# A change to a kernel

A Trainium2 kernel in raw Bass. Each change is traced through the code before it is run; then its result is given, and at the end why.

## The inputs

From the reference program:

~~~python
kernel_name = 'mk_hybrid_d1_jaxref_r8_fc9cd8'
~~~

The reference program's inputs, by name, type and shape:

~~~text
L0_attn_a_x: float32 [1, 1024, 256]
L0_attn_a_wq: float32 [2048, 256]
L0_attn_a_wk: float32 [512, 256]
L0_attn_a_wv: float32 [512, 256]
L0_attn_a_wo: float32 [256, 2048]
L0_attn_b_in_proj_w: float32 [1156, 256]
L0_attn_b_conv_w: float32 [640, 4]
L0_attn_b_conv_b: float32 [640]
L0_attn_b_dt_bias: float32 [4]
L0_attn_b_A_log: float32 [4]
L0_attn_b_D: float32 [4]
L0_attn_b_norm_w: float32 [512]
L0_attn_b_out_proj_w: float32 [256, 512]
L0_ffn_gate_w: float32 [8, 256]
L0_ffn_w_up: float32 [704, 256]
L0_ffn_w_gate: float32 [704, 256]
L0_ffn_w_down: float32 [256, 704]
L0_ffn_up_A: float32 [8, 16, 256]
L0_ffn_up_B: float32 [8, 704, 16]
L0_ffn_gate_A: float32 [8, 16, 256]
L0_ffn_gate_B: float32 [8, 704, 16]
L0_ffn_down_A: float32 [8, 16, 704]
L0_ffn_down_B: float32 [8, 256, 16]
~~~

## The kernel

This version passes the check below. Parts that the changes do not touch are left out, as marked.

~~~python
from contextlib import ExitStack
import numpy as np
import concourse.bass as bass
from concourse import mybir
F32 = mybir.dt.float32
F32R = mybir.dt.float32r
BF16 = mybir.dt.bfloat16
U16 = mybir.dt.uint16
U32 = mybir.dt.uint32
ALU = mybir.AluOpType
ACT = mybir.ActivationFunctionType
AX = mybir.AxisListType
P = 128
T = 1024
# ... lines 15 to 17 left out
HALF = T // 2
HT = NT // 2
HI, LO = 0, 1
# ... lines 21 to 23 left out
HEADS, KV, HD = 16, 4, 128
GROUP = HEADS // KV
SINK, WINDOW = 4, 32
QB, NB_Q = 30, 3
QT_LEN = QB * NB_Q
KB_WIN = QB + WINDOW
KBLK = SINK + KB_WIN
# ... lines 31 to 47 left out
ALPHA = 2.0
SLOTS = 2
INNER, NH, STATE, CONV = 512, 4, 64, 4
CB = 6
# ... lines 52 to 56 left out
PR_CW, PR_CB, PR_NW, PR_D, PR_DTB, PR_AL, PR_GW = 0, 24, 30, 34, 38, 42, 46
# ... lines 58 to 61 left out
PR_END = PR_WR + NT + SLOTS
# ... lines 63 to 77 left out
def build(nc, ins, out, phases=4):
    ctx = ExitStack()
    with ctx:
# ... lines 81 to 88 left out
        def at(name, shape, dt, offset):
            return nc.alloc_sbuf_tensor_at(name, shape, dt, offset=offset)
# ... lines 91 to 96 left out
        par = keep("params", [P, PR_END], F32)
# ... lines 98 to 110 left out
        A_PR = A_KW + -(-(W_SLOTS * NB_Q * KBLK * 4) // 32) * 32
        A_W = A_PR + -(-(3 * NB_Q * KBLK * 4) // 32) * 32 + 1056
        A_Q = A_W + 32768
# ... lines 114 to 122 left out
        PS = ctx.enter_context(nc.psum_tensor("psum", [P, 8, 512], F32))
        def bank(i):
            return PS[:, i, :]
        xT = at("xT_hl", [P, 2, KB, T], F32R, A_X)
        xn_in_xT = at("xn", [P, 2, KB, T], F32, A_X)
        def f32(ap):
            return ap.bitcast(F32)
# ... lines 130 to 146 left out
        def layer_norm(x_ready, xt_free, banks, banks_free):
# ... lines 148 to 151 left out
            def need(e, name, n):
                e.wait_ge(LN[name], turn * LN_EVENTS[name] + n)
# ... lines 154 to 183 left out
            def hi_act(e, h):
                for k in range(KB):
                    need(e, "tr", KB * h + k + 1)
                    e.activation(xT[:, HI, k, HALF * h:HALF * h + HALF], bank(banks[h][k]),
                                 ACT.Copy).then_inc(LN["hi"], 1)
            def lo_dve(e, h):
                need(e, "tr", KB * (h + 1))
                for k in range(KB):
                    need(e, "hi", 2 * h + k + 1)
                    seg = slice(HALF * h, HALF * h + HALF)
                    e.tensor_tensor(xT[:, LO, k, seg], bank(banks[h][k]), f32(xT[:, HI, k, seg]),
                                    ALU.subtract).then_inc(LN["lo"], 1)
# ... lines 196 to 210 left out
        def attention():
# ... lines 212 to 287 left out
            def sync(e):
                for n, name in enumerate(loads):
# ... lines 290 to 297 left out
                    if n == 3:
                        e.dma_start(cb_bits[:, :], ins["cb"]).then_inc(s_cb, 16)
                        e.dma_start(par[:, :], ins["par"]).then_inc(s_par, 16)
                        e.dma_start(cf[:, P:], ins["cf"][:, P:]).then_inc(s_par, 16)
            def w_hi(e, n):
                e.wait_ge(s_raw[n % 4], 16 * (n // 4 + 1))
                weight_free(e, n)
                e.activation(part(n, HI), raw[:, n % 4, :], ACT.Copy).then_inc(s_wh, 1)
            def w_lo(e, n):
                e.wait_ge(s_wh, n + 2)
                e.tensor_tensor(part(n, LO), raw[:, n % 4, :], f32(part(n, HI)), ALU.subtract).then_inc(s_wl, 1)
            wk_raw = raw[:, 0, :].rearrange("p (k n) -> p k n", k=KB)
            def wk_hi(e, pair):
                e.wait_ge(s_raw[0], 16)
                seg = slice(pair * 2 * HD, (pair + 1) * 2 * HD)
                e.activation(wk_hl[:, HI, :, seg], wk_raw[:, :, seg], ACT.Copy).then_inc(s_wh, 1)
            def wk_lo(e, pair):
                e.wait_ge(s_wh, pair + 1)
                seg = slice(pair * 2 * HD, (pair + 1) * 2 * HD)
                e.tensor_tensor(wk_hl[:, LO, :, seg], wk_raw[:, :, seg], f32(wk_hl[:, HI, :, seg]),
                                ALU.subtract).then_inc(s_wl if pair else s_wk, 1)
# ... lines 319 to 330 left out
            def pe(e):
# ... lines 332 to 354 left out
                def queries(n):
                    g, h = n // (2 * GROUP), n % GROUP
                    half = n // GROUP % 2
# ... lines 358 to 366 left out
                def scores(u):
# ... lines 368 to 372 left out
                    e.wait_ge(s_qt, g * 2 * GROUP + (GROUP if Q0[j] + QN[j] <= HALF else 2 * GROUP))
# ... lines 374 to 455 left out
            def act(e):
# ... lines 457 to 463 left out
                for k in range(KB):
                    gather(e, lambda o, i: e.activation(o, i, ACT.Copy), HI, k).then_inc(s_xg, 1)
                ln["ready"](e)
                for k in range(KB):
                    gather(e, lambda o, i: e.activation(o, i, ACT.Copy), LO, k).then_inc(s_xg, 1)
                def q_evac(n):
                    h, half, g = n % GROUP, n // GROUP % 2, n // (2 * GROUP)
# ... lines 471 to 475 left out
                    e.activation(qT[:, HALF * half:HALF * half + HALF, h], bank(7 if n == Q_PAIR else 6), ACT.Copy,
                                 scale=float(HD) ** -0.5).then_inc(s_qt, 1)
# ... lines 478 to 489 left out
                for j in range(NJ):
                    e.wait_ge(s_v, j + 1)
                    e.activation(v_hl[0:NK[j], HI, j, :], bank(4 + j % 2)[0:NK[j], :], ACT.Copy).then_inc(s_vhi, 1)
# ... lines 493 to 499 left out
                e.activation(gw_parts[:, :, HI, :], par[:, PR_GW:PR_CS].rearrange("p (k n) -> p k n", k=KB),
                             ACT.Copy).then_inc(s_gwh, 1)
                def pT_hi(u):
# ... lines 503 to 506 left out
                    e.activation(pT_hl[0:nk, u % 2, HI, 0:n], bank(2 + u % 2)[0:nk, 0:n], ACT.Copy).then_inc(s_phi, 1)
                def oT_hi(u):
# ... lines 509 to 514 left out
                    e.activation(out_view(oT_hl[:, HI], j), out_psum(u, j), ACT.Copy).then_inc(s_ohi, 1)
# ... lines 516 to 528 left out
            def dve(e):
                def keys_out(g, h):
                    e.wait_ge(s_k, KV * h + g + 1)
                    e.tensor_copy(kT[:, g, HALF * h:HALF * h + HALF], bank(4 * (1 - h) + g)).then_inc(s_kev, 1)
# ... lines 533 to 558 left out
                def row_max(u):
# ... lines 560 to 569 left out
                    e.tensor_tensor(masked, bank(u % 2)[0:rows, 0:n].rearrange("p (n k) -> p n k", n=parts),
                                    (cb[0:rows, B_M0:B_M1] if j == 0 else cb[0:rows, B_M1:B_END])
                                    .rearrange("p (n k) -> p n k", n=parts), ALU.add).then_inc(s_mask, 1)
# ... lines 573 to 576 left out
                for j in range(NJ):
# ... lines 578 to 580 left out
                    e.tensor_tensor(v_hl[0:NK[j], LO, j, :], bank(4 + j % 2)[0:NK[j], :],
                                    f32(v_hl[0:NK[j], HI, j, :]), ALU.subtract).then_inc(s_vlo, 1)
# ... lines 583 to 585 left out
                e.tensor_tensor(gw_parts[:, :, LO, :], par[:, PR_GW:PR_CS].rearrange("p (k n) -> p k n", k=KB),
                                f32(gw_parts[:, :, HI, :]), ALU.subtract).then_inc(s_gwl, 1)
                def pT_lo(u):
                    n, nk = GROUP * QN[units[u][1]], NK[units[u][1]]
                    e.wait_ge(s_phi, u + 1)
                    e.tensor_tensor(pT_hl[0:nk, u % 2, LO, 0:n], bank(2 + u % 2)[0:nk, 0:n],
                                    f32(pT_hl[0:nk, u % 2, HI, 0:n]), ALU.subtract).then_inc(s_plo, 1)
                def oT_lo(u):
                    g, j = units[u]
                    e.wait_ge(s_ohi, u + 1)
                    e.tensor_tensor(out_view(oT_hl[:, LO], j), out_psum(u, j), f32(out_view(oT_hl[:, HI], j)),
                                    ALU.subtract).then_inc(s_olo, 1)
                def add(n):
# ... lines 599 to 601 left out
                    e.tensor_tensor(x[:, n % NT, :], bank(7)[:, 0:D], x[:, n % NT, :], ALU.add).then_inc(s_add, 1)
# ... lines 603 to 631 left out
            def pool(e):
# ... lines 633 to 641 left out
                def normalise(u):
# ... lines 643 to 645 left out
                    if units[u][1] == 0:
                        e.tensor_tensor(p, p, spread(r, P), ALU.mult).then_inc(s_nrm, 1)
# ... lines 648 to 653 left out
                    e.tensor_tensor(z[:, :, 0:SINK], p[:, :, 0:SINK], spread(r, SINK), ALU.mult).then_inc(s_nrm, 1)
# ... lines 655 to 688 left out
        NPIECE = len(F_CUTS) - 1
        s_fraw = [sem(f"ffn_raw{n}") for n in range(NPIECE)]
        s_fwh, s_fwl, s_fwx = sem("ffn_w_hi"), sem("ffn_w_lo"), sem("ffn_w_stacked")
        F_NEAR = F_CUTS[4]
        f_near = at("ffn_w_raw", [P, F_NEAR], F32, A_W)
        f_far = at("ffn_w_raw_far", [P, F_END - F_NEAR], F32, A_Q + 16384)
# ... lines 695 to 701 stand in the diff
        FS = {n: sem(f"ffn_{n}") for n in F_EVENTS}
        TOP_DVE = {n: i + 1 for i, n in enumerate(("mt", "gm", "dg", "nmc", "rs", "wt", "wlo"))}
        TOP_PE = {n: i + 1 for i, n in enumerate(("mtT", "nm", "sum", "wT"))}
        def ffn(tag, first, before):
            um_hl = at(f"{tag}_um", [P, 2, SLOTS, 2, 2, HALF], F32R, A_Q)
            wb = at(f"{tag}_wb", [P, SLOTS, T], F32, A_Q + 32768)
            mT = at(f"{tag}_mT", [P, 3, T], BF16, A_Q + 40960)
            hot = at(f"{tag}_hot", [P, SLOTS, NT, P], BF16, A_Q + 47104)
            U_CH = A_Q + 51200
            us_hl = at(f"{tag}_us", [P, 2, 2, 2, HALF], F32R, U_CH + 8192)
            assert U_CH + 24576 <= 229344
            ch_hl = at(f"{tag}_ch_hl", [P, 2, SLOTS, 2, HALF], F32R, A_W)
            mix_hl = at(f"{tag}_mix_hl", [P, 2, 2, HALF], F32R, A_W + 16384)
            sil = at(f"{tag}_sil", [P, SLOTS, HALF], F32, A_W + 24576)
            tt = at(f"{tag}_t", [P, SLOTS, HALF], F32, A_W + 28672)
# ... lines 717 to 723 stand in the diff
            slot_rows = at(f"{tag}_slot_rows", [P, SLOTS, P], F32R, A_W + 17408)
            wr_rhs = at(f"{tag}_weight_rows_rhs", [P, 2, HT, P], F32R, A_W + 20480)
            lg = small[:, 0:64]
            m8 = small[:, 64:128].rearrange("p (t k) -> p t k", k=8)
            idx = small[:, 128:192].bitcast(U32)
            idxf = lg.rearrange("p (t k) -> p t k", k=8)
# ... lines 730 to 733 left out
            def need(e, name, n):
                e.wait_ge(FS[name], turn * F_EVENTS[name] + n)
# ... lines 736 to 741 left out
            def upA(which, w, k):
                o = (F_UPA, F_GTA)[which] + k * P
# ... lines 744 to 751 left out
            def w_hi(e, n):
                e.wait_ge(s_fraw[n], 16)
                e.activation(w_hl[:, HI, piece(n)], raw(n), ACT.Copy).then_inc(s_fwh, 1)
            def w_lo(e, n):
                e.wait_ge(s_fwh, n + 1)
                e.tensor_tensor(w_hl[:, LO, piece(n)], raw(n), f32(w_hl[:, HI, piece(n)]),
                                ALU.subtract).then_inc(s_fwl, 1)
            def half(h):
                return slice(HALF * h, HALF * h + HALF)
# ... lines 761 to 787 left out
            def top(e, h):
                seg = slice(32 * h, 32 * h + 32)
                need(e, "lgr", h + 1)
                e.tensor_reduce(lg[:, seg].rearrange("p (t n) -> p t n", t=HT),
                                bank((1, 6)[h])[:, 0:HT * GW_K].rearrange("p (t w n) -> p t n w", t=HT, w=2),
                                AX.X, ALU.add).then_inc(FS["lgc"], 1)
# ... lines 794 to 818 left out
            LORA_COLS = (slice(0, HALF // 2), slice(HALF // 2, HALF))
# ... lines 820 to 858 left out
            def pe(e):
# ... lines 860 to 881 left out
                for s in range(SLOTS):
# ... lines 883 to 891 left out
                need(e, "ex", SLOTS)
# ... lines 893 to 897 left out
                second(0)
                weigh(0)
                def down(i):
                    h, b = i // HB, ORDER[i]
                    opens, closes = i % HB == 0, i % HB == HB - 1
                    if i == 0:
# ... lines 904 to 910 stand in the diff
                            if s == 0:
                                e.wait_ge(s_fwx, 1)
                            need(e, "cx", 2 * h + s + 1)
                            for w in (HI, LO):
                                m = e.matmul(bank(6 + s), blk(HI, b, FB_DA, ER), ch_hl[:, i % 2, s, w, :],
                                             start=False, stop=closes and w == LO)
# ... lines 917 to 919 left out
                        if closes:
                            m.then_inc(FS["da"], 1)
# ... lines 922 to 924 left out
                    for t in range(HT):
                        if h == 1 and opens and t % 2 == 0:
                            need(e, "add", t // 2 + 1)
                        if i in PACKED:
                            for w in (HI, LO):
# ... lines 930 to 970 left out
            def act(e):
                def split(*pieces):
                    if first:
                        for n in pieces:
                            w_hi(e, n)
                def a_hi(h, parts=(0, 1)):
                    for which in parts:
                        need(e, "u", 2 * h + which + 1)
                        e.activation(us_hl[:, h, which, HI, :], bank(4 + which), ACT.Copy,
                                     scale=ALPHA).then_inc(FS["uhi"], 1)
                def mask_out(h, s):
                    need(e, "mk", 2 * h + s + 1)
                    e.activation(mT[:, s, half(h)], bank(MASK_BANK[h][s]), ACT.Copy).then_inc(FS[("mk0", "mk1")[s]], 1)
# ... lines 984 to 990 left out
                e.activation(lgT[:, :], bank(6)[0:GW_K, :], ACT.Copy).then_inc(FS["lgt"], 1)
# ... lines 992 to 1002 left out
                def silu(i, s):
                    need(e, "ab"[s], i + 1)
                    if i >= 1:
                        need(e, f"t{s}", i)
                    packed = i in PACKED
                    rows, at_rows = (slice(0, REST), slice(REST, P)) if packed else (slice(0, P), slice(0, P))
                    e.activation(sil[at_rows, s, :], bank(i % 2)[rows, :], ACT.Silu).then_inc(FS[f"sil{s}"], 1)
# ... lines 1010 to 1012 left out
                e.activation(wr, bank(7)[:, 2 * P:3 * P], ACT.Copy).then_inc(FS["wrh"], 1)
                silu(0, 0)
                need(e, "top_dve", TOP_DVE["wlo"])
                for t in range(HT):
                    m = e.activation(wr_rhs[:, 0, t, :], f32(wr), ACT.Copy, scale=par[:, WR_HALF + t:WR_HALF + t + 1])
                m.then_inc(FS["wr0"], 1)
                def weights_out(h):
                    for s in range(SLOTS):
                        need(e, "wb", 2 * h + s + 1)
                        e.activation(wb[:, s, half(h)], bank(wb_bank(h, s)), ACT.Copy).then_inc(FS["wbc"], 1)
                silu(0, 1)
                weights_out(0)
                def hi_slot(i, s):
# ... lines 1026 to 1028 left out
                    e.activation(ch_hl[:, i % 2, s, HI, :], ch[:, i % 2, s, :], ACT.Copy).then_inc(FS["chh"], 1)
                def hi_parts(i):
# ... lines 1031 to 1035 left out
                    if i == 0:
                        weights_out(1)
                    need(e, "mix", i + 1)
                    e.activation(mix_hl[:, i % 2, HI, :], mix[:, i % 2, :], ACT.Copy).then_inc(FS["mxh"], 1)
                def lora_hi(h):
                    for n, cols in enumerate(LORA_COLS):
# ... lines 1042 to 1048 stand in the diff
                    if i == MASK_STEP + 1:
                        mask_out(1, 0)
                    if 1 <= i < N:
                        silu(i, 0)
                    if i == 1:
                        split(4)
                    if i >= 2:
                        silu(i - 1, 1)
# ... lines 1057 to 1062 left out
                    if i == 1:
                        split(5)
                    if i == 2:
                        split(6, 7)
                    if i == MASK_STEP and first:
                        e.wait_ge(s_fwl, HB + 1)
                        stacked = slice(F_BLK + (HB - 1) * FB + FB_DN, F_BLK + HB * FB)
                        e.activation(w_hl[0:REST, HI, stacked], f32(w_hl[0:REST, LO, stacked]),
                                     ACT.Copy).then_inc(s_fwx, 1)
# ... lines 1072 to 1079 left out
            def dve(e):
                def split(*pieces):
                    if first:
                        for n in pieces:
                            w_lo(e, n)
# ... lines 1085 to 1090 left out
                def a_lo(h, parts=(0, 1)):
                    for which in parts:
                        need(e, "uhi", 2 * h + which + 1)
                        e.scalar_tensor_tensor(out=us_hl[:, h, which, LO, :], in0=bank(4 + which), scalar=ALPHA,
                                               in1=f32(us_hl[:, h, which, HI, :]), op0=ALU.mult,
                                               op1=ALU.subtract).then_inc(FS["ulo"], 1)
                def mask_diff(h):
                    need(e, "mk0", h + 1)
                    need(e, "mk1", h + 1)
                    e.tensor_tensor(mT[:, 2, half(h)], mT[:, 1, half(h)], mT[:, 0, half(h)],
                                    ALU.subtract).then_inc(FS["mk2"], 1)
                def gated(i, s):
# ... lines 1103 to 1107 left out
                    e.tensor_tensor(tt[rows, s, :], to_bank(i, 1)[rows, :], sil[rows, s, :],
                                    ALU.mult).then_inc(FS[f"t{s}"], 1)
                def masked(h, *parts):
                    for n in parts:
                        s, which, w = n // 4, n // 2 % 2, n % 2
# ... lines 1113 to 1117 left out
                        e.tensor_tensor(um_hl[:, h, s, which, w, :], f32(us_hl[:, h, which, w, :]),
                                        mT[:, (0, 2)[s], half(h)], ALU.mult).then_inc(FS["um"], 1)
# ... lines 1120 to 1135 left out
                e.tensor_scalar(DG, ident[0:2, 0:2], GM, None, ALU.mult).then_inc(FS["top_dve"], 1)
# ... lines 1137 to 1146 left out
                e.tensor_tensor(w_rep.rearrange("p (q k t) -> p q k t", q=copies, k=SLOTS),
                                EX.rearrange("p (o k) t -> p o k t", o=1).broadcast_to(wide),
                                RS.rearrange("p (o k u) -> p o k u", o=1, u=1).broadcast_to(wide),
                                ALU.mult).then_inc(FS["top_dve"], 1)
                masked(0, 4, 5)
                need(e, "wrh", 1)
                e.scalar_tensor_tensor(out=wr, in0=f32(wr), scalar=par[:, CS_LO:CS_LO + 1], in1=bank(7)[:, 2 * P:3 * P],
                                       op0=ALU.mult, op1=ALU.add).then_inc(FS["top_dve"], 1)
# ... lines 1155 to 1158 left out
                def slot(i, s):
# ... lines 1160 to 1169 left out
                    if i - 2 in PACKED:
                        need(e, "cx", 2 * PACKED.index(i - 2) + s + 1)
                    e.tensor_tensor(ch[:, i % 2, s, :], tt[:, s, :], wb[:, s, half(h)], ALU.mult).then_inc(FS[f"ch{s}"], 1)
                def mixed(i):
                    for s in range(SLOTS):
# ... lines 1175 to 1177 left out
                    if i - 2 in PACKED:
                        need(e, "mx", PACKED.index(i - 2) + 1)
                    e.tensor_tensor(mix[:, i % 2, :], ch[:, i % 2, 0, :], ch[:, i % 2, 1, :], ALU.add).then_inc(FS["mix"], 1)
                def lo_slot(i, s):
                    need(e, "chh", 2 * i + s + 1)
                    rows = slice(REST, P) if i in PACKED else slice(0, P)
                    e.tensor_tensor(ch_hl[rows, i % 2, s, LO, :], ch[rows, i % 2, s, :],
                                    f32(ch_hl[rows, i % 2, s, HI, :]), ALU.subtract).then_inc(FS["chl"], 1)
                def lo_parts(i):
                    if i < N - 1:
                        lo_slot(i, 0)
                    lo_slot(i, 1)
                    need(e, "mxh", i + 1)
                    rows = slice(REST, P) if i in PACKED else slice(0, P)
                    e.tensor_tensor(mix_hl[rows, i % 2, LO, :], mix[rows, i % 2, :],
                                    f32(mix_hl[rows, i % 2, HI, :]), ALU.subtract).then_inc(FS["mxl"], 1)
# ... lines 1194 to 1212 stand in the diff
                        t = HT * h + 2 * b
                        e.tensor_tensor(x[:, t:t + 2, :], bank(4 + b).rearrange("p (t n) -> p t n", t=2),
                                        x[:, t:t + 2, :], ALU.add).then_inc(FS["add"], 1)
                for i in range(N + 1):
                    if i == HB + 2:
                        lora_mask(0)
# ... lines 1219 to 1233 left out
                    if i == HB + 2:
                        add(0, 0)
                        gated(i - 1, 1)
                        add(0, 1)
# ... lines 1238 to 1266 left out
            def pool(e):
# ... lines 1268 to 1276 left out
                def stacked_rows(h):
# ... lines 1278 to 1280 left out
                    for s in range(SLOTS):
                        need(e, f"ch{s}", i + 1)
                        e.tensor_copy(ch_hl[0:REST, i % 2, s, LO, :], ch[REST:P, i % 2, s, :]).then_inc(FS["cx"], 1)
                        need(e, "cx", 2 * h + s + 1)
                    need(e, "mix", i + 1)
                    e.tensor_copy(mix_hl[0:REST, i % 2, LO, :], mix[REST:P, i % 2, :]).then_inc(FS["mx"], 1)
# ... lines 1287 to 1310 left out
        def mixer(before):
# ... lines 1312 to 1324 left out
            cb_pre = at("conv_cb", [P, T], F32, A_W + 28672)
# ... lines 1326 to 1328 left out
            halo = small[:, 0:CB * (CONV - 1)].rearrange("p (b k) -> p b k", b=CB)
            parts = small[:, 64:64 + CB * (CONV - 1)].rearrange("p (b k) -> p b k", b=CB)
            carry = small[:, 32:32 + CB * (CONV - 1)].rearrange("p (b k) -> p b k", b=CB)
            V, AV, E1, TWO, RATIO, SQ, SERIES, R1, SP, DT, DA, RL = (sd[:, 32 * i:32 * i + 32] for i in range(12))
            AN, VE, RI = sm[:, 0:4], sm[:, 8:16], sm[:, 16:24]
            slots = ([A_Q + 2048 * i for i in range(7)] + [A_Q + 16384 + 2048 * i for i in range(8)]
                     + [A_W + 2048 * i for i in range(4)] + [A_W + 24576, A_W + 26624, A_W + 28672])
# ... lines 1336 to 1348 left out
            CONVS = [0] + list(range(2, CB))
            ce, st, gy = (pair(n) for n in ("c_exp", "state", "gated"))
            g2 = [at(f"gated_sq{n}", [P, NH, P], F32, slots.pop(0))[:, :, :] for n in range(2)]
            g_hi = at("g_hi", [P, NH, P], F32R, slots.pop(0))[:, :, :]
            g_lo = at("g_lo", [P, NH, P], F32R, slots.pop(0))[:, :, :]
            LAST = (NT - 2, NT - 1)
            g_last = {c: [at(f"g_hi_last{c % 2}", [P, NH, P], F32R, xdd_at[c % 2])[:, :, :],
# ... lines 1356 to 1361 stand in the diff
            assert A_Q + 81408 <= 229344
            TAPS = CONV - 1
# ... lines 1364 to 1370 stand in the diff
            phase = {"next": {}}
            upto = cf[:, C_UPTO:C_UPTO + P]
            DT_DONE = 15
            LOG_SERIES = (2.00000001, 0.66666322, 0.40024595, 0.27965158, 0.28157778)
            NB = CB + NH
            order = ([(b, 0) for b in (0, 1, 6, 7, 8, 9, 2, 3, 4, 5)]
                     + [(b, 1) for b in (1, 0, 2, 3, 4, 5, 6, 7, 8, 9)])
            IN_BANK = [0, 2, 1, 3, 6, 1, 2, 4, 5, 0, 6, 1, 3, 2, 4, 5, 6, 7, 6, 7]
            is_conv = lambda b: b != 1 and b < CB
# ... lines 1380 to 1396 stand in the diff
                return slice(M_CUTS[n], M_CUTS[n + 1])
            def w_part(b, which, k):
                if b < 2:
                    return w0[which][:, (b * KB + k) * P:(b * KB + k + 1) * P]
                w, o = (wc_hl, 2) if b < CB else (wz_hl, CB)
                return w[:, which, ((b - o) * KB + k) * P:((b - o) * KB + k + 1) * P]
            W_ORDER = ("0", "out", "z", "c")
            WL_ORDER = ("out", "0", "dt", "z", "c")
            def w_hi0(e):
                e.wait_ge(S["raw"], 16 * 4)
                e.activation(w0[HI], m_raw[:, piece(0)], ACT.Copy).then_inc(S["wh"], 1)
            def w_lo0(e):
                e.wait_ge(S["wh"], W_ORDER.index("0") + 1)
                e.tensor_tensor(w0[LO], m_raw[:, piece(0)], f32(w0[HI]), ALU.subtract).then_inc(S["wl"], 1)
                e.wait_ge(S["wl"], WL_ORDER.index("0") + 1)
                second = lambda w: w0[w][:, KB * P:2 * KB * P].rearrange("p (k n) -> p k n", k=KB)[:, :, NH:DT_ROWS]
                e.tensor_copy(second(HI), f32(second(LO))).then_inc(S["wl"], 1)
            def w_hi_out(e):
                for h in range(NH):
                    o = M_OUT + h * D
                    m = e.activation(w_out[HI][:, h * D:(h + 1) * D], m_raw[:, o:o + D], ACT.Copy,
                                     scale=par[:, PR_NW + h:PR_NW + h + 1])
                m.then_inc(S["wh"], 1)
            def w_lo_out(e):
                e.wait_ge(S["wh"], W_ORDER.index("out") + 1)
# ... lines 1422 to 1427 left out
            def w_hi_in(e):
                before["um1_done"](e)
                e.activation(wz_hl[:, HI, :], m_raw[:, piece(2)], ACT.Copy).then_inc(S["wh"], 1)
                e.activation(wc_hl[:, HI, :], m_raw[:, piece(1)], ACT.Copy).then_inc(S["wh"], 1)
            def w_lo_z(e):
                e.wait_ge(S["wh"], W_ORDER.index("z") + 1)
                e.tensor_tensor(wz_hl[:, LO, :], m_raw[:, piece(2)], f32(wz_hl[:, HI, :]),
                                ALU.subtract).then_inc(S["wl"], 1)
            def w_lo_conv(e):
                e.wait_ge(S["wh"], W_ORDER.index("c") + 1)
                e.tensor_tensor(wc_hl[:, LO, :], m_raw[:, piece(1)], f32(wc_hl[:, HI, :]),
                                ALU.subtract).then_inc(S["wl"], 1)
            def in_proj(e, n):
                b, h = order[n]
                e.wait_ge(S["wl"], WL_ORDER.index("0" if b < 2 else "c" if b < CB else "z") + 1)
# ... lines 1443 to 1445 left out
                if b == 1:
                    e.wait_ge(S["wl"], WL_ORDER.index("dt") + 1)
# ... lines 1448 to 1464 left out
            def half(h):
                return slice(HALF * h, HALF * h + HALF)
# ... lines 1467 to 1472 left out
            def pe(e):
# ... lines 1474 to 1499 left out
                def decays(c):
# ... lines 1501 to 1513 left out
                    if c == 0:
                        conv_done(e, 7)
                        e.wait_ge(S["sl"], NC // 2)
                        e.wait_ge(S["bcz"], 1)
                    else:
                        e.wait_ge(S["bt"], c)
# ... lines 1520 to 1526 left out
                    if c == 0:
# ... lines 1528 to 1530 left out
                        e.wait_ge(S["sl"], NC)
# ... lines 1532 to 1534 left out
                def outputs(c):
# ... lines 1536 to 1548 left out
                    if c < NT - 1:
                        e.wait_ge(S["xdd"], c + 1)
                        e.wait_ge(S["bt"], c + 1)
                        e.matmul(bank(5), btok[:, c % 2, :], xdd[c % 2].rearrange("p h l -> p (h l)"),
                                 start=True, stop=True).then_inc(S["St"], 1)
                def project(c):
                    if c == 0:
                        e.wait_ge(S["wl"], WL_ORDER.index("out") + 1)
                    if c >= 2:
                        e.wait_ge(S["fin"], c - 1)
                    folded = c in FOLDED
                    if folded:
                        e.wait_ge(S["gs"], FOLDED.index(c) + 1)
# ... lines 1562 to 1573 left out
                    m.then_inc(S["O"], 1)
# ... lines 1575 to 1585 left out
            def act(e):
                def last_tap(n):
                    b, h = order[n]
                    e.wait_ge(S["ip"], n + 1)
                    if n == 0:
                        before["tt_done"](e)
                    if h == 0:
                        e.activation(halo[:, b, :], bank(IN_BANK[n])[:, HALF - TAPS:HALF], ACT.Copy)
# ... lines 1594 to 1599 stand in the diff
                    e.activation(dt_in[0:DT_ROWS, half(h)], bank(IN_BANK[n])[0:DT_ROWS, :], ACT.Copy).then_inc(S["ipz"], 1)
                def silu_z(n):
                    b, h = order[n]
                    e.wait_ge(S["ip"], n + 1)
                    e.activation(zs[:, b - CB, half(h)], bank(IN_BANK[n]), ACT.Silu).then_inc(S["ipz"], 1)
                def silu(i):
                    b, h = order[convs[i]]
                    conv_done(e, i)
                    if h:
                        e.wait_ge(S["join"], CONVS.index(b) + 1)
                    if b == 0:
                        e.wait_ge(S["bcz"], 1)
                        for n, rows in enumerate((slice(STATE, P), slice(0, STATE))):
                            m = e.activation(bcT[0:STATE, n, half(h)], cb_pre[rows, half(h)], ACT.Silu)
                        m.then_inc(S["sl"], 1)
# ... lines 1615 to 1631 stand in the diff
                e.activation(E1, AV, ACT.Exp, scale=-1.0).then_inc(S["dt_act"], 1)
                last_tap(12)
                silu(2)
                last_tap(13)
                silu(3)
                last_tap(14)
                last_tap(15)
                silu_z(16)
                silu(4)
                silu_z(17)
                silu(5)
                silu_z(18)
                silu(6)
                silu_z(19)
                for i in range(7, NC):
                    silu(i)
                for i in range(NT + 2):
                    c = i
                    if c < NT:
# ... lines 1651 to 1658 left out
                        e.activation(btok[:, c % 2, :], bank(2)[:, P:2 * P], ACT.Copy).then_inc(S["bt"], 1)
# ... lines 1660 to 1665 left out
                        for h in range(NH):
                            m = e.activation(xd[c % 2][:, h, :], bank(3)[:, tile(h)], ACT.Copy,
                                             scale=DT[:, c * NH + h:c * NH + h + 1])
                        m.then_inc(S["X"], 1)
                        if c == 0:
                            e.wait_ge(S["cm"], 3)
                            e.activation(DA, DA, ACT.Exp).then_inc(S["da"], 1)
                    if 2 <= i <= NT - 1:
                        c = i - 1
                        e.wait_ge(S["st"], c)
                        if c == 1:
                            e.wait_ge(S["da"], 1)
                        for h in range(NH):
                            m = e.activation(st_t[:, h, :], st[c % 2][:, h, :], ACT.Copy,
                                             scale=DA[:, c * NH + h:c * NH + h + 1])
                        m.then_inc(S["st1"], 1)
                    if i in (0, HT - 1):
                        h = i // (HT - 1)
                        e.activation(xsD[:, NH - 1, half(h)], xs[:, NH - 1, half(h)], ACT.Copy,
                                     scale=par[:, PR_D + NH - 1:PR_D + NH]).then_inc(S["xda"], 1)
                    if i >= 2:
# ... lines 1687 to 1690 left out
                        elif c:
                            e.wait_ge(S["O"], c)
                        e.activation(g_part(c, HI), gy[c % 2], ACT.Copy).then_inc(S["ghi"], 1)
# ... lines 1694 to 1697 left out
            def dve(e):
                ln["stats"](e, *range(HT, NT))
                ln["veps"](e, 1)
                emitted = iter(CV_ORDER)
                def conv(*taps):
                    for i, d in taps:
                        assert next(emitted) == (i, d)
                        b, h = order[convs[i]]
# ... lines 1706 to 1721 stand in the diff
                e.wait_ge(S["dt_dve"], 1)
                e.tensor_tensor(t3(V), t3(V), repeat(par[:, PR_DTB:PR_DTB + NH], NT), ALU.add).then_inc(S["dt_dve"], 1)
# ... lines 1724 to 1730 stand in the diff
                e.wait_ge(S["cs"], 1)
                e.tensor_copy(cm, bank(0)[:, 0:P]).then_inc(S["cm"], 1)
                e.wait_ge(S["cm"], 1)
                e.scalar_tensor_tensor(out=cm, in0=f32(cm), scalar=par[:, CS_LO:CS_LO + 1], in1=bank(0)[:, 0:P],
                                       op0=ALU.mult, op1=ALU.add).then_inc(S["cm"], 1)
                e.tensor_copy(DA, bank(0)[:, P:P + NT * NH]).then_inc(S["cm"], 1)
                conv((6, 3), (7, 2), (8, 1), (7, 3), (8, 2), (9, 1), (8, 3), (9, 2), (9, 3))
                def mean_square(c):
                    e.wait_ge(S["O"], c + 1)
                    e.tensor_scalar(VE[:, c:c + 1], bank(6 + c % 2)[:, D:D + 1], 1.0 / INNER, 1e-5, ALU.mult,
                                    ALU.add).then_inc(S["ve"], 1)
                def mix(c):
                    if c >= 2:
                        e.wait_ge(S["Y"], c - 1)
                    e.wait_ge(S["bt"], c + 1)
                    e.wait_ge(S["L"], 2 * c + 1)
                    e.tensor_tensor(wt[c % 2], repeat(bank(2)[:, 0:P], NH), Lm[c % 2], ALU.mult).then_inc(S["wt"], 1)
                    e.wait_ge(S["L"], 2 * c + 2)
                    e.tensor_tensor(ce[c % 2], bank(1).rearrange("p (h l) -> p h l", h=NH),
                                    repeat(bcT[:, 1, tile(c)], NH), ALU.mult).then_inc(S["ce"], 1)
                def final(c):
                    e.wait_ge(S["ri"], c + 1)
                    e.scalar_tensor_tensor(out=x[:, c, :], in0=bank(6 + c % 2)[:, 0:D], scalar=RI[:, c:c + 1],
                                           in1=x[:, c, :], op0=ALU.mult, op1=ALU.add).then_inc(S["fin"], 1)
                def split(c):
                    e.wait_ge(S["ghi"], c + 1)
                    if c in LAST:
                        e.wait_ge(S["xdd"], c)
                    e.tensor_tensor(g_part(c, LO), gy[c % 2], f32(g_part(c, HI)), ALU.subtract).then_inc(S["glo"], 1)
                    if c in FOLDED:
                        e.wait_ge(S["g2"], c + 1)
                        if c >= 2:
                            e.wait_ge(S["ss"], c - 1)
                        e.tensor_reduce(g2s[:, c % 2, :], g2[c % 2].rearrange("p h l -> p l h"), AX.X,
                                        ALU.add).then_inc(S["gs"], 1)
                def new_state(c):
                    new = st[(c + 1) % 2]
                    e.wait_ge(S["St"], c + 1)
                    add = bank(5).rearrange("p (h l) -> p h l", h=NH)
                    if c:
                        e.wait_ge(S["st1"], c)
                        e.wait_ge(S["Y"], c)
                        e.tensor_tensor(new, add, st_t, ALU.add).then_inc(S["st"], 1)
                    else:
                        e.tensor_copy(new, add).then_inc(S["st"], 1)
                def with_skip(c):
# ... lines 1777 to 1782 left out
                    e.tensor_tensor(gy[c % 2], bank(4).rearrange("p (h l) -> p h l", h=NH), xsD[:, :, tile(c)],
                                    ALU.add).then_inc(S["y"], 1)
# ... lines 1785 to 1800 left out
                split(NT - 3)
# ... lines 1802 to 1806 left out
                split(NT - 2)
# ... lines 1808 to 1813 left out
                split(NT - 1)
# ... lines 1815 to 1820 left out
                final(NT - 1)
                early(phase, "stats", e, NT - 1)
                early(phase, "logits_copy0", e)
            t3 = lambda a: a.rearrange("p (t h) -> p t h", h=NH)
            def pool(e):
                before["free"](e)
# ... lines 1827 to 1833 stand in the diff
                    e.tensor_tensor(carry[:, tiles, :], halo[:, tiles, :], tap(0, TAPS), ALU.mult)
                    e.tensor_tensor(parts[:, tiles, 0:2], halo[:, tiles, 1:3], tap(1, 2), ALU.mult)
                    e.tensor_tensor(parts[:, tiles, 2:3], halo[:, tiles, 2:3], tap(2, 1), ALU.mult).then_inc(S["part"], 1)
                    e.wait_ge(S["part"], 3 * n + 1)
                    e.tensor_tensor(carry[:, tiles, 0:2], carry[:, tiles, 0:2], parts[:, tiles, 0:2],
                                    ALU.add).then_inc(S["part"], 1)
# ... lines 1840 to 1846 stand in the diff
                    n = b - 2
                    e.wait_ge(S["sl"], i + 1)
                    e.tensor_scalar(xsD[:, n, half(h)], xs[:, n, half(h)], par[:, PR_D + n:PR_D + n + 1], None,
                                    ALU.mult).then_inc(S["xd"], 1)
                done = [0]
                def step(i):
# ... lines 1853 to 1855 left out
                def join(i):
                    b, h = order[convs[NC // 2 + i]]
                    out = dst(b)[:, HALF:HALF + TAPS]
                    conv_done(e, NC // 2 + i)
                    e.wait_ge(S["part"], 3 if b == 0 else 6)
                    e.tensor_tensor(out, out, carry[:, b, :], ALU.add).then_inc(S["join"], 1)
# ... lines 1862 to 1864 left out
                step(e.tensor_scalar(TWO, E1, 2.0, None, ALU.add))
                step(e.tensor_scalar(AN, AN, -1.0, None, ALU.mult))
                e.wait_ge(S["dt_dve"], 4)
                step(e.tensor_tensor(RATIO, E1, R1, ALU.mult))
                step(e.tensor_tensor(SQ, RATIO, RATIO, ALU.mult))
                step(e.tensor_scalar(SERIES, SQ, LOG_SERIES[4], LOG_SERIES[3], ALU.mult, ALU.add))
                for term in LOG_SERIES[2::-1]:
                    step(e.tensor_tensor(SERIES, SERIES, SQ, ALU.mult))
# ... lines 1873 to 1882 left out
                e.tensor_scalar(mask_r, repeat(upto, NH), -1.0, -MASKED, ALU.add, ALU.mult).then_inc(S["mb"], 1)
# ... lines 1884 to 1889 left out
                def select(c):
                    if c >= 2:
                        e.wait_ge(S["de"], c - 1)
                    e.tensor_scalar(sel[:, c % 2, :], f32(cm), par[:, CS_LA + c:CS_LA + c + 1],
                                    par[:, CS_LB + c:CS_LB + c + 1], ALU.mult, ALU.add).then_inc(S["sel"], 1)
                select(0)
                e.wait_ge(S["rhs"], 1)
                e.tensor_scalar(rhs_col, f32(rhs_cs), par[:, CS_FIRST:CS_FIRST + 1], None, ALU.mult).then_inc(S["rhs"], 1)
# ... lines 1898 to 1903 left out
                def inverse_rms(c):
                    e.wait_ge(S["ve"], c + 1)
                    e.tensor_tensor(RI[:, c:c + 1], VE[:, c:c + 1], minus_half[:, 0:1], ALU.pow).then_inc(S["ri"], 1)
                def gate(c):
                    e.wait_ge(S["y"], c + 1)
                    e.tensor_tensor(gy[c % 2], gy[c % 2], zs[:, :, tile(c)], ALU.mult).then_inc(S["g"], 1)
                for c in range(NT - 1):
# ... lines 1911 to 1917 left out
                    e.tensor_tensor(xdd[c % 2], xd[c % 2], Lm[c % 2][:, :, P - 1:P].broadcast_to([P, NH, P]),
                                    ALU.mult).then_inc(S["xdd"], 1)
# ... lines 1920 to 1934 left out
            def banks_free2(e):
                e.wait_ge(S["ce"], NT)
                e.wait_ge(S["bt"], NT)
# ... lines 1938 to 1941 left out
            phase.update(sync=sync, pe=pe, act=act, dve=dve, pool=pool, spare=5, banks_free=banks_free,
                         banks_free2=banks_free2, us_free=lambda e: e.wait_ge(S["y"], NT),
                         x_ready=lambda e, t: e.wait_ge(S["fin"], t + 1),
                         xt_free=lambda e, h: e.wait_ge(S["ip"], 2 * NB),
                         free=lambda e: e.wait_ge(S["fin"], NT))
# ... lines 1947 to 1959 left out
        def _(e):
# ... lines 1961 to 1964 left out
            last = chain[-1]
# ... lines 1966 to 2014 left out
def pack(i):
# ... lines 2016 to 2040 left out
    B, C = slice(INNER, INNER + STATE), slice(INNER + STATE, INNER + 2 * STATE)
    fill = lambda w: np.concatenate([w, np.zeros((P - w.shape[0],) + w.shape[1:], f)])
    order = lambda w, dt: np.concatenate([w[C], w[B], fill(np.concatenate([dt, dt])), w[:INNER]])
    cw, cbias = order(a["attn_b_conv_w"], np.zeros((0, CONV), f)), order(a["attn_b_conv_b"], np.zeros(0, f))
    row = lambda v: np.broadcast_to(v[None, :], (P, v.shape[0]))
    par = [cw.reshape(CB, P, CONV).transpose(1, 0, 2), cbias.reshape(CB, P).T,
# ... lines 2047 to 2069 left out
~~~

## The check

Each version is built for the chip and then run in the instruction-level simulator with its race detector on. The run must end, and the outputs must be finite and agree with the reference within bounds. A version can fail by a data race, a semaphore race, a deadlock, NaN or inf, wrong values, a read of memory that it has not written, or a refusal by the build. The simulator fills memory that was never written with NaN and refuses most reads of bytes that still belong to an earlier tile.

## Change 1, to the kernel above

~~~diff
--- before.py
+++ after.py
@@ -695,7 +695,7 @@
         assert A_V + 2 * F_END * 4 <= A_W and 4 * F_NEAR <= 16384 and 4 * (F_END - F_NEAR) <= 16384
         F_EVENTS = dict(lg=2, lgt=2, lgr=2, lgc=2, m8=NT, ix=NT, ixf=2, hot=4, top_dve=7, top_pe=4, ex=SLOTS,
                         wb=4, wbc=4, u=4, uhi=4, ulo=4, mk=4, mk0=2, mk1=2, mk2=2, um=16,
-                        da=4, dd0=4, dd=4, dh=4, dl=4, y=4, add=4)
+                        da=4, dd0=2, dd=4, dh=4, dl=4, y=4, add=4)
         F_EVENTS |= dict(wrh=1, wr0=1, wr1=1)
         F_EVENTS |= dict(z=4, cx=4, mx=2)
         F_EVENTS |= {n: 2 * HB for n in "a b d sil0 sil1 t0 t1 ch0 ch1 mix mxh mxl".split()} | dict(chh=4 * HB, chl=4 * HB)
@@ -717,7 +717,7 @@
             lgT = at(f"{tag}_lgT", [GW_K, HALF], F32, A_W + 30720)
             ch = at(f"{tag}_ch", [P, 2, SLOTS, HALF], F32, U_CH)
             mix = at(f"{tag}_mix", [P, 2, HALF], F32, U_CH + 8192)
-            dd = at(f"{tag}_dd", [P, 3, HALF], F32, U_CH + 12288)
+            dd = at(f"{tag}_dd", [P, HALF], F32, U_CH + 12288)
             d_hl = at(f"{tag}_d_hl", [P, 2, HALF], F32R, U_CH + 18432)
             wr = at(f"{tag}_weight_rows", [P, P], F32R, A_W + 16384)[:, :]
             w_rep = at(f"{tag}_weights_repeated", [P, P], F32, A_W + 16896)[:, :]
@@ -904,7 +904,7 @@
                         need(e, "wbc", 4)
                         need(e, "ulo", 4)
                     if h == 1 and opens:
-                        need(e, "dd0", 2)
+                        need(e, "dd", len(LORA_COLS))
                     for s in range(SLOTS):
                         need(e, "chl", 2 * i + s + 1)
                         if i in PACKED:
@@ -1042,7 +1042,7 @@
                         need(e, "dd", 2 * h + n + 1)
                         if h:
                             need(e, "y", n + 1)
-                        e.activation(d_hl[:, HI, cols], dd[:, 2, cols], ACT.Copy).then_inc(FS["dh"], 1)
+                        e.activation(d_hl[:, HI, cols], dd[:, cols], ACT.Copy, scale=ALPHA).then_inc(FS["dh"], 1)
                 for i in range(N + 1):
                     if i == HB + 2:
                         lora_hi(0)
@@ -1194,19 +1194,20 @@
                 def lora_mask(h):
                     if h:
                         need(e, "dl", 2 * h)
-                    for s in range(SLOTS):
-                        need(e, "da", 2 * h + s + 1)
-                        e.scalar_tensor_tensor(out=dd[:, s, :], in0=bank(6 + s), scalar=ALPHA, in1=mT[:, s, half(h)],
-                                               op0=ALU.mult, op1=ALU.mult).then_inc(FS["dd0"], 1)
-                    need(e, "dd0", 2 * (h + 1))
+                    need(e, "da", 2 * h + 1)
+                    e.tensor_tensor(dd[:, :], bank(6), mT[:, 0, half(h)], ALU.mult).then_inc(FS["dd0"], 1)
+                    need(e, "da", 2 * h + 2)
+                    need(e, "dd0", h + 1)
+                    taken = mT[:, 1, half(h)].bitcast(U16)
                     for cols in LORA_COLS:
-                        e.tensor_tensor(dd[:, 2, cols], dd[:, 0, cols], dd[:, 1, cols], ALU.add).then_inc(FS["dd"], 1)
+                        e.copy_predicated(dd[:, cols], taken[:, cols], bank(7)[:, cols]).then_inc(FS["dd"], 1)
                     for n, cols in enumerate(LORA_COLS):
                         need(e, "dh", 2 * h + n + 1)
                         if h:
                             need(e, "y", n + 1)
-                        e.tensor_tensor(d_hl[:, LO, cols], dd[:, 2, cols], f32(d_hl[:, HI, cols]),
-                                        ALU.subtract).then_inc(FS["dl"], 1)
+                        e.scalar_tensor_tensor(out=d_hl[:, LO, cols], in0=dd[:, cols], scalar=ALPHA,
+                                               in1=f32(d_hl[:, HI, cols]), op0=ALU.mult,
+                                               op1=ALU.subtract).then_inc(FS["dl"], 1)
                 def add(h, *banks):
                     for b in banks:
                         need(e, "y", 2 * h + b + 1)
@@ -1356,6 +1357,8 @@
                           at(f"g_lo_last{c % 2}", [P, NH, P], F32R, Lm_at[(c + 1) % 2])[:, :, :]] for c in LAST}
             def g_part(c, w):
                 return g_last[c][w] if c in LAST else (g_hi, g_lo)[w]
+            FAR = (0, 1)
+            far = at("far_tap", [P, len(FAR), HALF], F32, A_W)
             st_t = at("state_decayed", [P, NH, P], F32, A_W + 30720)[:, :, :]
             assert not slots
             btok = at("b_tok", [P, 2, P], F32, A_Q + 80384)
@@ -1364,7 +1367,7 @@
             FOLDED = range(1, NT - 3)
             dst = lambda b: cb_pre[:, :] if b == 0 else xs[:, b - 2, :]
             names = ("xda cs cm rhs mb sel gs da raw wh wl bcz ip tap ipz part join cv sl xd dt dt_dve dt_pool dt_act de L G xt X xdd wt ce Y St st1 st y g ghi glo g2 ss "
-                     "ve ri O fin bt").split()
+                     "ve ri O fin bt gt").split()
             S = {n: sem(f"ssd_{n}") for n in names}
             ln = layer_norm(before["x_ready"], before["xt_free"], ((0, 2), (1, 3)),
                             lambda e, h: before["banks_free"](e) if h == 0 else e.wait_ge(S["ipz"], 5))
@@ -1380,17 +1383,27 @@
             convs = [n for n, (b, h) in enumerate(order) if is_conv(b)]
             others = [n for n, (b, h) in enumerate(order) if not is_conv(b)]
             NC = len(convs)
-            CV_ORDER = [(0, 1), (0, 2), (0, 3), (1, 1), (1, 2), (1, 3), (2, 1), (3, 1), (2, 2), (3, 2), (2, 3), (3, 3),
+            TAP_ORDER = [(0, "near"), (0, "far"), (1, "near"), (1, "far")] + [(i, "near") for i in range(2, NC)]
+            CV_ORDER = [(0, 1), (0, 2), (1, 1), (1, 2), (2, 1), (2, 2), (2, 3), (3, 1), (3, 2), (3, 3),
                         (4, 1), (4, 2), (5, 1), (4, 3), (5, 2), (6, 1), (5, 3), (6, 2), (7, 1), (6, 3), (7, 2), (8, 1),
                         (7, 3), (8, 2), (9, 1), (8, 3), (9, 2), (9, 3)]
-            assert len(CV_ORDER) == TAPS * NC
+            assert len(CV_ORDER) == TAPS * NC - len(FAR) and len(TAP_ORDER) == NC + len(FAR)
+            def tap_at(i, which="near"):
+                return TAP_ORDER.index((i, which)) + 1
             def cv_at(i, tap):
                 return CV_ORDER.index((i, tap)) + 1
+            def conv_read(e, i):
+                if i in FAR:
+                    e.wait_ge(S["tap"], tap_at(i, "far"))
+                e.wait_ge(S["cv"], cv_at(i, TAPS - 1 if i in FAR else TAPS))
             def conv_done(e, i):
-                e.wait_ge(S["cv"], cv_at(i, TAPS))
+                if i in FAR:
+                    e.wait_ge(S["gt"], FAR.index(i) + 1)
+                else:
+                    conv_read(e, i)
             def bank_taken(e, n):
                 if n in convs:
-                    conv_done(e, convs.index(n))
+                    conv_read(e, convs.index(n))
                 else:
                     e.wait_ge(S["ipz"], others.index(n) + 1)
             def piece(n):
@@ -1594,6 +1607,11 @@
                     tap = PR_CW + CONV * b + CONV - 1
                     e.activation(dst(b)[:, half(h)], bank(IN_BANK[n]), ACT.Identity, scale=par[:, tap:tap + 1],
                                  bias=par[:, PR_CB + b:PR_CB + b + 1]).then_inc(S["tap"], 1)
+                def far_tap(i):
+                    b, h = order[convs[i]]
+                    tap = PR_CW + CONV * b + CONV - 1 - TAPS
+                    e.activation(far[:, FAR.index(i), :], bank(IN_BANK[convs[i]]), ACT.Copy,
+                                 scale=par[:, tap:tap + 1]).then_inc(S["tap"], 1)
                 def dt_copy(n):
                     b, h = order[n]
                     e.wait_ge(S["ip"], n + 1)
@@ -1615,17 +1633,19 @@
                         return
                     e.activation(dst(b)[:, half(h)], dst(b)[:, half(h)], ACT.Silu).then_inc(S["sl"], 1)
                 last_tap(0)
+                far_tap(0)
                 dt_copy(1)
                 for n in range(2, 6):
                     silu_z(n)
                 last_tap(6)
+                far_tap(1)
                 last_tap(7)
                 ln["hi"](e, 1)
                 silu(0)
                 last_tap(8)
                 last_tap(9)
+                dt_copy(10)
                 silu(1)
-                dt_copy(10)
                 e.activation(AN, par[:, PR_AL:PR_AL + NH], ACT.Exp).then_inc(S["dt_act"], 1)
                 last_tap(11)
                 e.wait_ge(S["dt_dve"], 3)
@@ -1706,16 +1726,16 @@
                         src = bank(IN_BANK[convs[i]])
                         out = dst(b)[:, half(h)]
                         tap = par[:, PR_CW + CONV * b + CONV - 1 - d:PR_CW + CONV * b + CONV - d]
-                        e.wait_ge(S["tap"], i + 1)
+                        e.wait_ge(S["tap"], tap_at(i))
                         if d > 1:
                             e.wait_ge(S["cv"], cv_at(i, d - 1))
                         e.scalar_tensor_tensor(out=out[:, d:HALF], in0=src[:, 0:HALF - d], scalar=tap,
                                                in1=out[:, d:HALF], op0=ALU.mult, op1=ALU.add).then_inc(S["cv"], 1)
                 conv((0, 1), (0, 2))
                 ln["norm"](e, 1)
-                conv((0, 3), (1, 1), (1, 2))
+                conv((1, 1), (1, 2), (2, 1))
                 ln["lo"](e, 1)
-                conv((1, 3), (2, 1), (3, 1), (2, 2), (3, 2), (2, 3), (3, 3))
+                conv((2, 2), (2, 3), (3, 1), (3, 2), (3, 3))
                 e.wait_ge(S["dt"], 1)
                 e.tensor_reduce(t3(V), bank(7)[:, 0:NT * DT_ROWS].rearrange("p (t w h) -> p t h w", t=NT, w=2),
                                 AX.X, ALU.add).then_inc(S["dt_dve"], 1)
@@ -1724,7 +1744,7 @@
                 e.wait_ge(S["dt_dve"], 2)
                 e.scalar_tensor_tensor(out=AV, in0=V, scalar=-1.0, in1=V, op0=ALU.mult,
                                        op1=ALU.max).then_inc(S["dt_dve"], 1)
-                conv((4, 1), )
+                conv((4, 1))
                 e.wait_ge(S["dt_pool"], 2)
                 e.reciprocal(R1, TWO).then_inc(S["dt_dve"], 1)
                 conv((4, 2), (5, 1), (4, 3), (5, 2), (6, 1), (5, 3), (6, 2), (7, 1))
@@ -1827,7 +1847,7 @@
                 e.memset(bcT[:, :, :], 0.0).then_inc(S["bcz"], 1)
                 ln["rstd"](e, 1)
                 def carries(n, tiles, last):
-                    e.wait_ge(S["tap"], last + 1)
+                    e.wait_ge(S["tap"], tap_at(last))
                     b0, nb = tiles.start, tiles.stop - tiles.start
                     taps = par[:, PR_CW + CONV * b0:PR_CW + CONV * (b0 + nb)].rearrange("p (b k) -> p b k", b=nb)
                     tap = lambda k, wide: taps[:, :, k:k + 1].broadcast_to([P, nb, wide])
@@ -1840,7 +1860,14 @@
                     e.wait_ge(S["part"], 3 * n + 2)
                     e.tensor_tensor(carry[:, tiles, 0:1], carry[:, tiles, 0:1], parts[:, tiles, 2:3],
                                     ALU.add).then_inc(S["part"], 1)
+                def far_add(i):
+                    b, h = order[convs[i]]
+                    out = dst(b)[:, half(h)][:, TAPS:HALF]
+                    conv_read(e, i)
+                    e.tensor_tensor(out, far[:, FAR.index(i), 0:HALF - TAPS], out, ALU.add).then_inc(S["gt"], 1)
                 carries(0, slice(0, 1), 0)
+                far_add(0)
+                far_add(1)
                 carries(1, slice(2, CB), NC // 2 - 1)
                 def make_xd(i):
                     b, h = order[convs[i]]
~~~

### Trace

1. Hunks in order.
 - F_EVENTS: `dd0` 4 → 2.
 - `dd` shrinks from [P, 3, HALF] to [P, HALF] at U_CH + 12288.
 - PE `down`: the wait `dd0 >= 2` becomes `dd >= 2`.
 - ACT `lora_hi`: reads `dd[:, cols]` with scale ALPHA.
 - DVE `lora_mask`: masked multiply of bank 6, `copy_predicated` from bank 7 under `mT[:, 1]` as U16, and a scaled LO.
 - Mixer: new buffer `far` at A_W (4096 bytes), and new semaphore `gt`.
 - New `TAP_ORDER`, `CV_ORDER`, `conv_read`, `conv_done` and `bank_taken`.
 - ACT: new `far_tap(0)` and `far_tap(1)`; `dt_copy(10)` moves ahead of `silu(1)`.
 - DVE: convs reordered, (0,3) and (1,3) gone, `conv((4, 1), )` respelled.
 - Pool: `carries` waits on `tap_at(last)`; new `far_add(0)` and `far_add(1)`.

2. Counts of dd0 and dd. One `dd0` increment per h gives 2 per ffn, matching `dd0=2`. Two `dd` increments per h give 4, matching `dd=4`. `need(e, "dd0", h + 1)` asks 1, then 2. The turn offsets agree with these totals.

3. May PE overwrite banks 6 and 7 at h == 1 too early? Its wait is now `dd` at 2. Bank 6 is read by the dd0 instruction, and both copies come after `need(e, "dd0", 1)`. Bank 7 is read by the two copies themselves. Value 2 therefore covers every reader.

4. Are the values equal? Old: 2·(b6·m0 + b7·m1). New: dd = b6·m0, replaced by b7 where m1 is nonzero, and 2·dd is formed later. The two slots pick different experts by the top-k, so m0 is 0 wherever m1 is 1. The bf16 1.0 is 0x3F80, nonzero as U16, and 0.0 is zero. ALPHA = 2 is exact, HI is the rounding of 2·dd, and LO is `dd*ALPHA - HI`. The result agrees.

5. Is `copy_predicated` legal? Output is F32 in SBUF, mask is a 2-byte SBUF view with the width of bf16, and data is F32 in PSUM. Only one tensor input comes from PSUM, as the Trainium skill's PSUM page requires of VectorE. `mT[:, 1, half(h)]` is written by ACT under `mk1`, which DVE waits for in `mask_diff(h)`. The skill does not say which mask dtypes the instruction takes, so this stays a small doubt.

6. Reuse of `dd` at h = 1. `need(e, "dl", 2)` implies that both dh reads and both dl reads of h = 0 are done, since each dl waits for its dh. The new tile is a third of the old one, starting at the same byte.

7. Tap numbering. `convs` = [0, 6, 7, 8, 9, 11, 12, 13, 14, 15], so NC = 10. ACT emits last_tap(0), far_tap(0), last_tap(6), far_tap(1), last_tap(7), and so on. That is near0=1, far0=2, near1=3, far1=4, near2=5, up to near9=12, the same as `TAP_ORDER`.

8. `CV_ORDER` rows hold 10 + 12 + 6 = 28 = 3·10 − 2. Emission: (0,1),(0,2) | (1,1),(1,2),(2,1) | (2,2),(2,3),(3,1),(3,2),(3,3) | (4,1) | (4,2)…(7,1) | (6,3)…(9,3). The in-loop assert holds at every trip. `conv((4, 1))` passes one tuple through `*taps`, just as the form with a trailing comma did.

9. Mathematics of the third-back tap. `far` = src times column PR_CW + CONV·b + 0, which is the old column for d = 3. Pool adds `far[0:509]` to `out[3:512]`, the same range as d = 3. Both units have h = 0, so no halo is involved.

10. Who owns A_W..A_W+4096 before? ffn's `ch_hl` (16384 bytes) does. PE waits for chl, and for i in PACKED also for cx, before reading it. ACT writes `far` after last_tap(0) waits `ip >= 1`, a completion of a PE matmul that follows the down steps that read these bytes. The tensor engine page states that matmuls complete in program order. Where `in_proj(0)` is emitted is left out, but nothing printed places it ahead of the down loop.

11. Who owns the bytes afterwards? Of 22 slots, the last ten printed pops are ce, st, gy, g2, g_hi and g_lo if `pair` takes two each. Indices 15 and 16 (A_W, A_W+2048) are then st[1] and gy[0]. st[1] is first written after `St >= 1`; that lies behind `decays(0)`, which waits for `sl >= 5`. The fifth silu follows silu(0) and silu(1), which wait for `gt` 1 and 2. Both Pool reads of `far` are thus finished.

12. Pool `far_add(i)`: `conv_read` waits tap 2 (4 for i=1) and cv `cv_at(i, 2)` = 2 (4). `far` is written, DVE has finished its last update of `out`, and silu waits `gt`. All operands are in SBUF, so the no-PSUM rule for GpSimd is kept.

13. Bank release. For n = 9 in bank 0, `bank_taken` uses conv_read(0): far tap done and cv 2, so both ACT and DVE readers are finished. n = 13 in bank 2 (used by n = 6) does likewise with 4 and 4.

14. Can ACT's `far_tap(0)` and DVE's `conv (0,1)` read bank 0 together? Conv waits only `tap_at(0)` = 1, and far is 2, so they can overlap. The PSUM page says that on silicon even read against read in one bank × quadrant raises PSUM_COLLISION. The bytes are only read, so no ordering of data is broken; the result turns on whether the race detector counts reads against reads. The separate far wait in `conv_read` covers the write that follows. This is the riskiest pair.

15. Deadlock by the moves? ACT reaches `dt_copy(10)` after last_tap(9); it needs in_proj(10), hence xT half 1 and DVE `ln["lo"](1)`. DVE before that needs (2,1), tap 5 = last_tap(7), which ACT issues before `ln["hi"](1)`. No cycle. silu(1) needs gt 2, that is cv 4 and tap 4, all earlier. Pool's far_add(1) precedes carries(1), which needs tap_at(4) = 7 (last_tap(9)). The order closes.

16. `ipz` order: others = [1,2,3,4,5,10,16,…]; dt_copy(10) is still sixth. `ipz >= 5` for layer norm is untouched.

17. Weighing: counts, values and lifetimes close. The riskiest new access is far_tap's read of banks 0 and 2 beside conv's reads, an overlap of reads only; the later bank write is closed by `conv_read`. The mask operand's legality comes second. The forecast is a pass, with a data race report as the main alternative.

Verdict before the run: it passes the check (chance of passing: 70 in 100).

### Result

The version failed with a data race.

~~~text
PsumBankConflict: PSUM bank conflict (core 0): DVE READ(psum) and the earlier Activation READ(psum) both use PSUM bank 0, partitions 0-31, and nothing orders them: the earlier instruction is Activation instruction #408 and engine DVE is only synchronized with Activation instructions through #407.
Prior Instruction I-4832 : ACT Activation out=[dt.float32@far_tap_143_set:[[1024, 128], [1, 512]]] in=[dt.float32@psum_set:[[4096, 128], [1, 512]], 0, dt.float32@params_52_set:[[98, 128], [1, 1]], 0] func=ActivationFunctionType.Copy  update:S[ssd_tap]++1
Current Instruction I-6680 : DVE TensorScalarPtr wait:S[ssd_tap]>=1 out=[dt.float32@conv_cb_109_set+1:[[1024, 128], [1, 511]]] in=[dt.float32@psum_set:[[4096, 128], [1, 511]], dt.float32@params_52_set+2:[[98, 128], [1, 1]], dt.float32@conv_cb_109_set+1:[[1024, 128], [1, 511]]] op0=AluOpType.mult reverse0=False op1=AluOpType.add reverse1=False apply_transpose=False is_tensor_scalar_addr=False is_scalar_tensor_tensor=True is_tensor_tensor_scan=False negate_second_output=False  update:S[ssd_cv]++1
~~~

## Trying a fix

Step 14 found this pair: `far_tap(0)`, Activation #408 on bank 0, against DVE's first `conv`, synchronized only through #407 by `ssd_tap` >= 1. The `conv` wait must count the far tap for both units in `FAR`; unit 1 in bank 2 has the same gap.

~~~diff
--- before.py
+++ after.py
@@ -1727,5 +1727,5 @@
                         out = dst(b)[:, half(h)]
                         tap = par[:, PR_CW + CONV * b + CONV - 1 - d:PR_CW + CONV * b + CONV - d]
-                        e.wait_ge(S["tap"], tap_at(i))
+                        e.wait_ge(S["tap"], tap_at(i, "far" if i in FAR else "near"))
                         if d > 1:
                             e.wait_ge(S["cv"], cv_at(i, d - 1))
~~~

The waits become 2 for unit 0 and 4 for unit 1, so both ACT reads of each bank end before DVE reads it. ACT issues each `far_tap` directly after its `last_tap` with no printed wait between, so no cycle appears, and no count changes. What remains is a fault hidden behind the first one: likely only in the reuse of A_W by `far` or in left-out users of `dd0`. A pass is favoured. Chance of passing: 84 in 100.

The patched version passed the check.

The run confirms that the raised wait in `conv` orders the reads of banks 0 and 2; the patched version was not run on a chip. The patch cures the fault and gives up only the overlap of each `far_tap` with the convs of its own unit, which was the conflict itself. The forecast's "both ACT reads of each bank" is short by one: the `halo` copy reads it too. Making `far_tap` wait for `cv_at(i, 2)` was another place (not run).

## Why change 1 failed

The rule comes from the message and from the Trainium skill's PSUM page: two different engines on one bank × 32-partition quadrant collide, ScalarE read with VectorE read included. It measured error status 1004 and mostly wrong data for colliding readers. A chip would likely be harmed whenever the two reads overlap (not run). Before the change, `last_tap` held the last Activation read of each conv bank, so `i + 1` was enough.

The trace in hindsight. Step 14 found the exact pair and cited the collision of two reads. It then set the fault aside: "The bytes are only read, so no ordering of data is broken; the result turns on whether the race detector counts reads against reads." That weighed the pair as if a PSUM conflict needed a write, although the PSUM page that the step cites states that reads against reads raise the error on the chip. Step 14 also asked only about bank 0; step 17 names bank 2 as well, but no step compares the wait of `(1, 1)`, 3, with the 4 of `far_tap(1)`.

Step 13 is right that `conv_read` protects the next PE write, but that wait sits after the convs and cannot order `far_tap` with them. Step 17 repeated the dismissal and ranked the found fault below a pass. The numbers of steps 7, 8 and 12 hold, and the patched version keeps them: 28 entries, 12 taps, `cv` 2 and 4.

To carry over. When a change adds an access, even a read, to a PSUM bank × quadrant that another engine also uses, order the two: raise the other engine's wait past the new access, or make the new access wait for the other engine. Two engines reading one bank × quadrant conflict even though no byte is written.
